# A change to a kernel

A Trainium2 kernel in raw Bass. Each change is traced through the code before it is run; then its result is given, and at the end why.

## The inputs

From the reference program:

~~~python
kernel_name = 'mk_macaron_d1_jaxref_r8_9a9d88'
~~~

The reference program's inputs, by name, type and shape:

~~~text
L0_attn_X: float32 [16, 256, 256]
L0_attn_Wq: float32 [256, 512]
L0_attn_Wk: float32 [256, 256]
L0_attn_Wv: float32 [256, 256]
L0_attn_Wo: float32 [512, 256]
L0_ffn_w_norm: float32 [256]
L0_ffn_w_router: float32 [256, 32]
L0_ffn_w_gate: float32 [32, 256, 176]
L0_ffn_w_up: float32 [32, 256, 176]
L0_ffn_w_down: float32 [32, 176, 256]
L0_ffn_sw_gate: float32 [256, 704]
L0_ffn_sw_up: float32 [256, 704]
L0_ffn_sw_down: float32 [704, 256]
L0_ffn_w_shared_gate: float32 [256, 1]
~~~

## The kernel

This version passes the check below. Parts that the changes do not touch are left out, as marked.

~~~python
from contextlib import ExitStack
import numpy as np
import concourse.bass as bass
from concourse import mybir
ACT = mybir.ActivationFunctionType
ALU = mybir.AluOpType
AX = mybir.AxisListType
F32 = mybir.dt.float32
F32R = mybir.dt.float32r
BF16 = mybir.dt.bfloat16
I32 = mybir.dt.int32
U32 = mybir.dt.uint32
NT = 32
NB = 8
D = 256
E = 32
F = 176
FS = 704
ROW = 264
TRASH = 4096
WEC = 1216
WSC = 1408
COST = {}
TABLES = {"silu": "silu", "es": "silu", "ex": "exp", "exp": "exp"}
OFF = {}
PRI = (10.0, 20.0, 60.0, 30.0, 15.0, 50.0, 52.0, 70.0)
class Queue:
    def __init__(self, name, sem, plan):
        self.name, self.sem, self.plan = name, sem, plan
        self.items, self.count, self.seen, self.clock, self.ready, self.table = [], 0, {}, 0.0, [], None
    def wait(self, keys):
        for key in keys:
            sem, value = self.plan.tokens[key]
            if self.seen.get(sem, 0) < value:
                self.items.append((sem, value))
                self.seen[sem] = value
    def put(self, build, sem, step, done, wait):
        self.items.append((build, sem, step))
    def __call__(self, builds, wait=(), done=None):
        self.wait(wait)
        builds = builds if isinstance(builds, list) else [builds]
        for build in builds[:-1]:
            self.put(build, None, 0, done, wait)
        self.plan.advance(self, wait, done)
        if done is None:
            self.put(builds[-1], None, 0, done, wait)
        else:
            self.count += 1
            self.plan.finish(done, self.sem, self.count, self.clock + 0.1)
            self.put(builds[-1], self.sem, 1, done, wait)
    def dma(self, build, wait, done, slot):
        self.wait(wait)
        slot[1] += 16
        self.plan.finish(done, slot[0], slot[1], self.plan.transfer(self, wait, done))
        self.put(build, slot[0], 16, done, wait)
    def when(self, builds, wait, done=None, pri=None):
        self.plan.step(self, lambda: self(builds, wait, done), wait, pri)
    def dma_when(self, build, wait, done, slot, pri=None):
        self.plan.step(self, lambda: self.dma(build, wait, done, slot), wait, pri)
    def emit(self, engine):
        for item in self.items:
            if len(item) == 2:
                engine.wait_ge(*item)
            else:
                build, sem, step = item
                ins = build(engine)
                if sem is not None:
                    ins.then_inc(sem, step)
def label(key):
    while isinstance(key, tuple):
        key = key[0]
    return key
class Plan:
    def __init__(self):
        self.tokens, self.time, self.held, self.blocked, self.lanes, self.fresh = {}, {}, {}, {}, {}, []
        self.queues, self.n, self.left, self.pri, self.now, self.bus = [], 0, 0, 50.0, 0.0, 0.0
    def advance(self, queue, wait, done):
        start = max([queue.clock, self.now] + [self.time[k] for k in wait])
        name = label(done)
        table = TABLES.get(name) if queue.name == "act" else None
        if table and table != queue.table:
            queue.table, start = table, start + 1.3
        queue.clock = start + (COST.get((queue.name, name), 0.5) if done is not None else 0.0)
    def transfer(self, queue, wait, done):
        start = max([queue.clock, self.now] + [self.time[k] for k in wait])
        if queue.name == "pool":
            queue.clock = start + 1.04
            return start + 3.2
        queue.clock = start + 0.48
        self.bus = max(self.bus, start + 1.13) + COST.get(("dma", label(done)), 1.0)
        return self.bus + 0.95
    def finish(self, key, sem, value, time):
        if key in self.tokens and key not in self.fresh:
            raise ValueError(f"{key} ends twice")
        self.tokens[key], self.time[key] = (sem, value), time
        self.fresh.append(key)
    def take(self, res):
        keys = self.held.get(res, [])
        if keys is None:
            raise ValueError(f"{res} is still in use at {self.now}")
        self.held[res] = None
        return keys
    def give(self, res, *keys):
        self.held[res] = list(keys)
    def free_at(self, res):
        keys = self.held.get(res, [])
        if keys is None or any(k not in self.time for k in keys):
            return None
        return max([self.time[k] for k in keys], default=0.0)
    def pick(self, *options):
        return min((t, n) for n, t in enumerate(self.free_at(o) for o in options) if t is not None)[1]
    def step(self, queue, fn, needs=(), pri=None, lane=None):
        self.n += 1
        self.left += 1
        s = (self.pri if pri is None else pri, self.n, queue, fn, list(needs), lane)
        if lane is not None:
            waiting = self.lanes.setdefault(lane, [])
            waiting.append(s)
            if len(waiting) > 1:
                return
        self.activate(s)
    def activate(self, s):
        for need in s[4]:
            if need[0] not in ("free", "any") and need not in self.tokens:
                self.blocked.setdefault(need, []).append(s)
                return
        s[2].ready.append(s)
    def due(self, s):
        time = 0.0
        for need in s[4]:
            if need[0] == "free":
                t = self.free_at(need[1])
            elif need[0] == "any":
                ts = sorted(t for t in map(self.free_at, need[2]) if t is not None)
                t = ts[need[1] - 1] if len(ts) >= need[1] else None
            else:
                t = self.time[need]
            if t is None:
                return None
            time = max(time, t)
        return time
    def run(self):
        while self.left:
            best = None
            for q in self.queues:
                for s in q.ready:
                    t = self.due(s)
                    if t is None:
                        continue
                    rank = (max(t, q.clock), s[0], s[1])
                    if best is None or rank < best[0]:
                        best = (rank, s)
            if best is None:
                for q in self.queues:
                    for s in q.ready[:12]:
                        print(q.name, s[0], s[3].__qualname__, [n for n in s[4] if n[0] in ("free", "any")])
                print({k: len(v) for k, v in list(self.blocked.items())[:30]})
                raise ValueError(f"{self.left} steps wait for each other")
            s = best[1]
            self.now, self.pri = best[0][0], s[0]
            s[2].ready.remove(s)
            self.left -= 1
            s[3]()
            if s[5] is not None:
                waiting = self.lanes[s[5]]
                waiting.pop(0)
                if waiting:
                    self.activate(waiting[0])
            fresh, self.fresh = self.fresh, []
            for key in fresh:
                for b in self.blocked.pop(key, ()):
                    self.activate(b)
def macaron_kernel(nc, X, ws, wsd, we, wr, wnorm, wqkv, wo, ident_d, iota_d, iotae_d, tri_d, cols_d,
                   sel_d, cs_d, out):
    top = ExitStack()
    bank = top.enter_context(nc.psum_tensor("banks", [128, 8, 512], F32))
    sem = lambda name: top.enter_context(nc.semaphore(name))
    plan = Plan()
    T, take, give = plan.tokens, plan.take, plan.give
    DS = {}
    PE, DVE, ACTQ, POOL, SP = plan.queues = [Queue(n, sem("done_" + n), plan) for n in
                                             ("pe", "dve", "act", "pool", "sp")]
    def slot(name):
        if name not in DS:
            DS[name] = [sem("dma_" + name), 0]
        return DS[name]
    def on(queue, *needs, pri=None, lane=None):
        return lambda fn: plan.step(queue, fn, needs, pri, lane)
    free = lambda *name: ("free", name)
    a_bank = lambda n, *banks: ("any", n, [("bank", b) for b in banks])
    def pick_bank(*banks):
        b = banks[plan.pick(*[("bank", b) for b in banks])]
        return b, take(("bank", b))
    dram = lambda name, shape: nc.dram_tensor("d_" + name, shape, F32, kind="Internal").ap()
    NF = 2
# ... lines 196 to 203 left out
    class Region:
        def __init__(self, base):
            self.base = self.at = base
        def __call__(self, name, shape, dt=F32):
            size = int(np.prod(shape[1:])) * (2 if dt == BF16 else 4)
            t = nc.alloc_sbuf_tensor_at(name, shape, dt, offset=self.at)
            self.at += (size + 31) // 32 * 32
            return t
    sb = Region((nc.sbuf_base + 31) // 32 * 32)
    ident = sb("ident", [128, 128])
# ... lines 214 to 230 left out
    base_a = sb.at
    hh.append(sb("hh1", [128, 2, 512], F32R))
    hl.append(sb("hl1", [128, 2, 512], F32R))
    so = [sb(f"so{i}", [128, D]) for i in range(4)]
    av = [sb(f"av{i}", [128, D]) for i in range(4)]
    base_b = sb.at
    ah = [sb(f"ah{i}", [128, 512], F32R) for i in range(3)]
    al = [sb(f"al{i}", [128, 512], F32R) for i in range(3)]
    base_c = sb.at
    xt = [sb(f"xt{i}", [128, 4, D]) for i in range(2)]
# ... lines 241 to 327 left out
    stagec = [sb(f"stagec{i}", [128, 128]) for i in range(2)]
    xt.append(sb("xt2", [128, 4, D]))
    rw.append(sb("rw2", [128, 4, ROW]))
    htf.append(sb("htf2", [128, 2, 512]))
    assert sb.at <= nc.sbuf_usable_end
    astage = Region(base_g)("astage", [128, 3072])
    def load(key, dst, src, name, wait=(), pri=0.0):
        SP.dma_when(lambda e: e.dma_start(dst, src), list(wait), key, slot(name), pri)
    def constants():
        def small():
            for dst, src in [(ident, ident_d), (stagec[0], iota_d), (iotae, iotae_d), (stagec[1], tri_d), (cols, cols_d)]:
                SP.dma(lambda e, dst=dst, src=src: e.dma_start(dst[:, :], src), [], "const", slot("const"))
            SP.dma(lambda e: e.dma_start(wrt[:, :, :].rearrange("p c n -> p (c n)"), wr), [], "const", slot("const"))
            SP.dma(lambda e: e.dma_start(wnb[:, :], wnorm.partition_broadcast(128)), [], "const", slot("const"))
# ... lines 342 to 362 left out
    def zero_rows(key, dst, n, width):
        src = zero[:, 0:width].unsqueeze(1).to_broadcast([128, n, width])
        SP.dma_when(lambda e: e.dma_start(dst.rearrange("(t p) d -> p t d", p=128), src), ["zero"], key, slot(key), 40.0)
    def rows4(dram_, b):
        return dram_[512 * b:512 * b + 512, :].rearrange("(j p) d -> p j d", p=128)
    def rows2(dram_, n):
        return dram_[256 * n:256 * n + 256, :].rearrange("(j p) d -> p j d", p=128)
    def rsqrt_steps(k, a_, y_, t_, last=None, wait=()):
        ai, yi = a_.bitcast(I32), y_.bitcast(I32)
        DVE.when(lambda e: e.tensor_scalar(yi, ai, 1, None, op0=ALU.logical_shift_right), [k("var")], k("yi"))
        DVE.when(lambda e: e.tensor_scalar(yi, yi, -1, 0x5F3759DF, op0=ALU.mult, op1=ALU.add), [k("yi")], k("y0"))
        for it in range(3):
            y = k(f"y{it}")
            o, w, d = (last or y_, list(wait), k("rstd")) if it == 2 else (y_, [], k(f"y{it + 1}"))
            DVE.when(lambda e: e.tensor_tensor(t_, y_, y_, op=ALU.mult), [y], k(f"sq{it}"))
            DVE.when(lambda e: e.scalar_tensor_tensor(t_, t_, -0.5, a_, op0=ALU.mult, op1=ALU.mult), [k(f"sq{it}")],
                     k(f"sh{it}"))
            DVE.when(lambda e, o=o: e.scalar_tensor_tensor(o, t_, 1.5, y_, op0=ALU.add, op1=ALU.mult),
                     [k(f"sh{it}")] + w, d)
    def pre(f, b, x_dram, pri):
        i = b % len(xt)
        X_, W_, H_, S_ = xt[i], rw[i], htf[i], sc[i]
# ... lines 385 to 387 left out
        given = lambda name, *keys: give(name + (f,), *keys)
        stage_ = lambda queue, name, *needs: on(queue, *needs, pri=pri, lane=(name, f))
        ready = [] if f == 0 else [("x2d", 2 * b), ("x2d", 2 * b + 1)]
        @on(SP, fr("xt", i), *ready, pri=pri if f or b > 1 else (-1.0, 0.15)[b], lane=("load_x", f))
        def load_x():
            SP.dma(lambda e: e.dma_start(X_[:, :, :], rows4(x_dram, b)), taken("xt", i) + ready, k("x"),
                   slot(f"x{i}"))
        @stage_(DVE, "stats", k("x"), fr("stat"))
        def stats():
            DVE([lambda e, j=j: e.bn_stats(st[:, j, :], X_[:, j, :]) for j in range(4)], [k("x")] + taken("stat"),
                k("st"))
            DVE.when([lambda e, j=j: e.bn_aggr(mv[:, j, :], st[:, j, :]) for j in range(4)], [k("st")], k("mv"))
            DVE.when([lambda e: e.tensor_scalar(a8[:, 0, :], mv[:, :, 1], 1e-5, None, op0=ALU.add),
                      lambda e: e.tensor_scalar(a8[:, 1, :], mv[:, :, 1], 1.0 + 1e-6, 1e-11, op0=ALU.mult,
                                                op1=ALU.add)], [k("mv")], k("var"))
            rsqrt_steps(k, a8[:, :, :], y8[:, :, :], t8[:, :, :])
        @stage_(DVE, "coefficients", fr("sc", i), fr("rw", i), k("rstd"))
        def coefficients():
            w, w_rw = taken("sc", i), taken("rw", i)
            DVE([lambda e: e.tensor_tensor(t8[:, :, :], y8[:, :, :], mv[:, :, 0].unsqueeze(1).to_broadcast([128, 2, 4]),
                                           op=ALU.mult),
                 lambda e: e.tensor_copy(S_[:, 0, :], y8[:, 1, :]),
                 lambda e: e.tensor_scalar(S_[:, 2, :], y8[:, 0, :], 0.5, 1.0, op0=ALU.mult, op1=ALU.add)],
                [k("rstd")] + w, k("mr"))
            DVE.when([lambda e: e.tensor_scalar(S_[:, 1, :], t8[:, 1, :], -1.0, None, op0=ALU.mult),
                      lambda e: e.tensor_scalar(S_[:, 3, :], t8[:, 0, :], -0.5, None, op0=ALU.mult)], [k("mr")],
                     k("sc"))
            given(("stat",), k("sc"))
            for j in range(4):
                POOL.when(lambda e, j=j: e.tensor_scalar(W_[:, j, 0:D], X_[:, j, :], S_[:, 0, j:j + 1],
                                                         S_[:, 1, j:j + 1], op0=ALU.mult, op1=ALU.add),
                          [k("sc")] + w_rw, k(("hn", j)), pri)
                POOL.when(lambda e, j=j: e.tensor_tensor(W_[:, j, 0:D], W_[:, j, 0:D], wnb[:, :], op=ALU.mult),
                          [k(("hn", j)), "const"], k(("h", j)), pri)
            for j in range(4):
                POOL.when(lambda e, j=j: e.tensor_scalar(X_[:, j, :], X_[:, j, :], S_[:, 2, j:j + 1],
                                                         S_[:, 3, j:j + 1], op0=ALU.mult, op1=ALU.add),
                          [k(("hn", j))], k(("res", j)), pri + 0.5)
            res = [k(("res", j)) for j in range(4)]
# ... lines 427 to 445 left out
        def router():
            (bk, w), wl_ = pick_bank(5, 6, 7), taken("lg")
            PE([lambda e, c=c, q=64 * (j % 2), m=128 * (j // 2), j=j: e.matmul(
                bank[q:q + 64, bk, m:m + 128], wrt[:, c, :], H_[:, c, 128 * j:128 * j + 128],
                start=(c == 0), stop=(c == 1)) for j0 in (0, 2) for c in range(2) for j in (j0, j0 + 1)],
               [k(("htf", 0)), k(("htf", 1))] + w, k("lgT"))
            given(("htf", i), k("lgT"), *([k("ht")] if b else [("hl", f, 0, 0), ("hl", f, 0, 1)]))
            ACTQ.when(lambda e: e.activation(lg[:, :], bank[:, bk, 0:256], ACT.Copy), [k("lgT")] + wl_, k("lg"))
            give(("bank", bk), k("lg"))
        @stage_(PE, "logits", a_bank(1, 5, 6, 7), fr("pr"), fr("rs"), k("lg"))
        def logits():
            (bk, w), wr_, wp = pick_bank(5, 6, 7), taken("rs"), taken("pr")
            L4 = bank[:, bk, 0:256].rearrange("p (j n) -> p j n", j=4)
            LE = L4[:, :, 0:32]
            PE([lambda e, h=h: e.transpose(bank[:, bk, 128 * h:128 * h + 128], lg[:, 128 * h:128 * h + 128],
                                           ident[:, :]) for h in range(2)], [k("lg")] + w, k("lgt"))
            given(("lg",), k("lgt"))
            DVE.when(lambda e: e.tensor_reduce(mx[:, :], LE, axis=AX.X, op=ALU.max), [k("lgt")] + wp, k("mx"))
            DVE.when(lambda e: e.tensor_tensor(pr[:, :, :], LE, over(mx[:, :]), op=ALU.subtract), [k("mx")], k("ls"))
            ACTQ.when([lambda e: e.activation(rs[:, :], L4[:, :, 32], ACT.Tanh, scale=0.5),
                       lambda e: e.activation(pr[:, :, :], pr[:, :, :], ACT.Exp)], [k("ls")] + wr_, k("ex"))
            give(("bank", bk), k("ex"))
# ... lines 468 to 501 left out
        def positions():
# ... lines 503 to 519 left out
            for h in range(2):
                DVE.when(lambda e, h=h: e.tensor_tensor(
                    am[:, 8 * h:8 * h + 8, :], iota[:, :].unsqueeze(1).to_broadcast([128, 8, 128]),
                    pk[:, 2 * h:2 * h + 2, :].rearrange("p j k -> p (j k)").unsqueeze(2).to_broadcast([128, 8, 128]),
                    op=ALU.is_equal), [k("pk"), "tri"], k(("am", h)))
        before = [("list", f, b - 1)] if b else []
        @stage_(PE, "slots", a_bank(1, 5, 6, 7), k(("am", 0)), k(("am", 1)), k("ohx"), *(before or [fr("lst")]))
        def slots_():
            bk, w = pick_bank(5, 6, 7)
            PE([lambda e, jk=jk, j=jk // 4, r=jk % 4: e.matmul(
                bank[:, bk, 0:64], am[:, jk, :], ohx[:, :, j, r, :], start=(jk == 0), stop=(jk == 15))
                for jk in range(16)], [k(("am", 0)), k(("am", 1)), k("ohx")] + w, k("lst"))
            given(("ohx",), k("lst"))
            flat = lst[:, :, :].rearrange("p a n -> p (a n)")
            if b == 0:
                DVE.when(lambda e: e.tensor_copy(flat, bank[:, bk, 0:64]), [k("lst")] + taken("lst"), k("list"))
            else:
                DVE.when(lambda e: e.tensor_tensor(flat, bank[:, bk, 0:64], flat, op=ALU.add), [k("lst")] + before,
                         k("list"))
            give(("bank", bk), k("list"))
    def indices(f, pri):
        k = lambda name: (name, f)
        @on(DVE, ("list", f, NB - 1), free("idx", f), pri=pri)
        def _():
            DVE([lambda e: e.tensor_scalar(ixa[:, :], lst[:, 0, :], 0.0, cols[:, 1:2], op0=ALU.is_equal, op1=ALU.mult),
                 lambda e: e.scalar_tensor_tensor(ixb[:, :], lst[:, 1, :], 128.0, lst[:, 0, :], op0=ALU.mult,
                                                  op1=ALU.add)], [("list", f, NB - 1)] + take(("idx", f)), k("ixb"))
            DVE.when(lambda e: e.scalar_tensor_tensor(idx[:, :], ixb[:, :], -1.0, ixa[:, :], op0=ALU.add,
                                                      op1=ALU.add), [k("ixb")], k("idx"))
    complete = set()
    def shared(f, sink, pri, quick):
        one = lambda fn, *a: (lambda: fn(*a))
        wah, w3 = {}, {}
        def products(b, p, col, name, cont):
            n, w = pick_bank(0, 1, 2)
            i, piece = b % 2, min(p // 2, 2)
            PE([lambda e, wt=wt, x=x, c=c, m=m: e.matmul(
                bank[:, n, :], wt[:, c, col:col + 128], x[i][:, c, :], start=(m == 0), stop=(m == 5))
                for m, (wt, x, c) in enumerate([(wt, x, c) for wt, x in ((wsh, hh), (wsl, hh), (wsh, hl))
                                                for c in range(2)])],
               [("hl", f, b, 0), ("hl", f, b, 1), ("wsl", piece)] + w, (name, f, b, p))
            if cont:
                give(("hh", f, i), (name, f, b, p))
            return n
        def gate(b, p):
            i = p % 2
            k = lambda name: (name, f, b, p)
            S_ = sa[i]
            n = products(b, p, 256 * p, "gate", p == 5)
            w = take(("sa", i))
            wah[b, p] = take(("ah", f, (6 * b + p) % 3))
            rows = 128 if p < 5 else 64
            ACTQ.when(lambda e: e.activation(S_[0:rows, :], bank[0:rows, n, :], ACT.Silu), [k("gate")] + w, k("silu"),
                      quick)
            if p < 5:
                give(("bank", n), k("silu"))
            else:
                finish_pair(b, p, n)
        def up(b, p):
            finish_pair(b, p, products(b, p, 256 * p + 128, "up", False))
        def finish_pair(b, p, n):
            i, s3 = p % 2, (6 * b + p) % 3
            k = lambda name: (name, f, b, p)
            S_, H3, L3 = sa[i], ah[s3], al[s3]
            if p < 5:
                DVE.when(lambda e: e.tensor_tensor(S_[:, :], S_[:, :], bank[:, n, :], op=ALU.mult),
                         [k("up"), k("silu")], k("a"), quick)
            else:
                DVE.when(lambda e: e.tensor_tensor(S_[0:64, :], S_[0:64, :], bank[64:128, n, :], op=ALU.mult),
                         [k("silu")], k("a"), quick)
            give(("bank", n), k("a"))
            rows = 128 if p < 5 else 64
            ACTQ.when(lambda e: e.activation(H3[0:rows, :], S_[0:rows, :], ACT.Copy), [k("a")] + wah[b, p], k("ah"), quick)
            if p < 5:
                DVE.when(lambda e: e.tensor_tensor(L3[:, :], S_[:, :], H3[:, :], op=ALU.subtract), [k("ah")], k("al"),
                         quick)
            else:
                DVE.when(lambda e: e.tensor_tensor(H3[64:128, :], S_[0:64, :], H3[0:64, :], op=ALU.subtract),
                         [k("ah")], k("al"), quick)
            give(("sa", i), k("al"))
        def down(b, p):
            s3 = (6 * b + p) % 3
            H3, L3 = ah[s3], al[s3]
            if p == 0:
                w3[b] = take(("bank", 3)) + take(("bank", 4))
            builds = []
            for j in range(4):
                o = bank[:, 3 + j // 2, 256 * (j % 2):256 * (j % 2) + 256]
                tok = slice(128 * j, 128 * j + 128)
                if p < 5:
                    terms = [(H3[:, tok], wdh[:, p, :]), (H3[:, tok], wdl[:, p, :]), (L3[:, tok], wdh[:, p, :])]
                else:
                    terms = [(H3[:, tok], wdh[:, 5, :]), (H3[0:64, tok], wdl[0:64, 5, :])]
                for m, (a, wt) in enumerate(terms):
                    builds.append(lambda e, a=a, wt=wt, o=o, first=(p == 0 and m == 0 and j % 2 == 0),
                                  last=(p == 5 and m == 1): e.matmul(o, a, wt, start=first, stop=last,
                                                                     skip_group_check=True))
            w = [("al", f, b, p), ("wdl", p // 3)] + (w3[b] if p == 0 else [])
            half = len(builds) // 2
            PE(builds[:half], w, ("down", f, b, p, 1))
            PE(builds[half:], w, ("down", f, b, p, 3))
            give(("ah", f, s3), ("down", f, b, p, 3))
            if p == 3 and plan.time.get(("adds", f), 1e9) < plan.now:
                complete.add((f, b))
                for j in range(4):
                    fetch_routed(4 * b + j, j)
            if p == 5:
                for j in range(4):
                    evacuate(b, j)
        def fetch_routed(t, j):
            @on(SP, ("free", ("av", f, j)), ("adds", f), pri=pri)
            def _():
                SP.dma(lambda e: e.dma_start(av[j][:, :], acc_d[f][128 * t:128 * t + 128, :]),
                       [("adds", f)] + take(("av", f, j)), ("av", f, t), slot(f"av{j}"))
        def evacuate(b, j):
# ... lines 635 to 637 left out
            if (f, b) in complete:
                DVE.when(lambda e: e.scalar_tensor_tensor(so[j][:, :], o, sg[:, t:t + 1], av[j][:, :], op0=ALU.mult,
                                                          op1=ALU.add), w + [("av", f, t)], ("so", f, t), quick)
                give(("av", f, j), ("so", f, t))
            else:
                ACTQ.when(lambda e: e.activation(so[j][:, :], o, ACT.Copy, scale=sg[:, t:t + 1]), w, ("so", f, t),
                          quick)
            if j % 2:
                give(("bank", 3 + j // 2), ("so", f, t - 1), ("so", f, t))
            if j == 3:
                give(("sg", b), *[("so", f, 4 * b + x) for x in range(4)])
            dst = (sink if (f, b) in complete else sh_d[f])[128 * t:128 * t + 128, :]
            SP.dma_when(lambda e: e.dma_start(dst, so[j][:, :]), [("so", f, t)], ("sh", f, t), slot(f"so{j}"))
            give(("so", f, j), ("sh", f, t))
        def prep(b):
            i = b % 2
            w = take(("hh", f, i))
            for c in range(2):
                src, ready = (hf, ("hf", f, b)) if b else (htf[0], (("htf", c), f, b))
                ACTQ.when(lambda e, c=c, src=src: e.activation(hh[i][:, c, :], src[:, c, :], ACT.Copy), [ready] + w,
                          ("hh", f, b, c), quick)
                (POOL if b else DVE).when(
                    lambda e, c=c, src=src: e.tensor_tensor(hl[i][:, c, :], src[:, c, :], hh[i][:, c, :],
                                                            op=ALU.subtract), [("hh", f, b, c)], ("hl", f, b, c),
                    quick)
            if b:
                SP.dma(lambda e: e.dma_start(hf[:, :, :].rearrange("p c n -> p (c n)"), ht_d[f][b]),
                       [("ht", f, b)] + take(("hf",)), ("hf", f, b), slot("hf"))
                give(("hf",), ("hl", f, b, 0), ("hl", f, b, 1))
        def add_down(b, p):
            needs = [("al", f, b, p), ("wdl", p // 3)]
            if p == 0:
                needs += [free("bank", 3), free("bank", 4)]
            if p == 5:
                needs += [free("so", f, j) for j in range(4)]
            plan.step(PE, one(down, b, p), needs, pri, ("shared", f))
        todo = [(b, p) for b in range(NB) for p in range(6)]
        for b in range(NB):
            plan.step(SP, one(prep, b), [free("hh", f, b % 2)] + ([("ht", f, b), free("hf")] if b else []), pri - 30.0, ("prep", f))
        for n, (b, p) in enumerate(todo):
            common = [("hl", f, b, 0), ("hl", f, b, 1), a_bank(1, 0, 1, 2)]
            plan.step(PE, one(gate, b, p), common + [("wsl", min(p // 2, 2)), free("sa", p % 2), free("ah", f, n % 3)], pri, ("shared", f))
            if p < 5:
                plan.step(PE, one(up, b, p), common, pri, ("shared", f))
            if n >= 2:
                add_down(*todo[n - 2])
        for bp in todo[-2:]:
            add_down(*bp)
    def experts(f, pri):
        PART = ((0, 704), (704, WEC))
        def expert(e):
# ... lines 689 to 692 left out
            given = lambda name, *keys: give(name + (f,), *keys)
            stage_ = lambda queue, name, *needs: on(queue, *needs, pri=pri + 0.1 * e, lane=(name, f))
            def weights(n):
                lo, hi = PART[n]
                @stage_(SP, f"fetch_w{n}", fr("wf", i, n))
                def fetch_w():
                    SP.dma(lambda q: q.dma_start(wf[i][:, lo:hi], we[e][:, lo:hi]), taken("wf", i, n), k(f"wf{n}"),
                           slot(f"wf{i}_{n}"))
                @stage_(ACTQ, f"split_w{n}", fr("wh", i, n), k(f"wf{n}"))
                def split_w():
                    ACTQ(lambda q: q.activation(wh[i][:, lo:hi], wf[i][:, lo:hi], ACT.Copy),
                         [k(f"wf{n}")] + taken("wh", i, n), k(f"wh{n}"))
                    DVE.when(lambda q: q.tensor_tensor(wl[i][:, lo:hi], wf[i][:, lo:hi], wh[i][:, lo:hi],
                                                       op=ALU.subtract), [k(f"wh{n}")], k(f"wl{n}"))
                    given(("wf", i, n), k(f"wl{n}"))
            weights(0)
            weights(1)
            deps = [("rows", f, b) for b in range(NB)] + [f"z_rows{f}"]
            @stage_(POOL, "fetch_g", fr("gr", g), ("idx", f), *deps)
            def fetch_g():
                POOL.dma(lambda q: q.indirect_dma_start(gr[g][:, :], None, rows_d[f],
                                                        bass.IndirectOffsetOnAxis(ap=idx[:, e:e + 1], axis=0)),
                         [("idx", f)] + deps + taken("gr", g), k("gr"), slot(f"gr{g}"))
            @stage_(PE, "rows_T", a_bank(1, 5, 6, 7), k("gr"), fr("gh", i))
            def rows_T():
                (bk, w), wg = pick_bank(5, 6, 7), taken("gh", i)
                PE([lambda q, c=c: q.transpose(bank[:, bk, 128 * c:128 * c + 128], gr[g][:, 128 * c:128 * c + 128],
                                               ident[:, :]) for c in range(2)], [k("gr")] + w, k("gT"))
                ACTQ.when(lambda q: q.activation(gh[i][:, :], bank[:, bk, 0:256], ACT.Copy), [k("gT")] + wg, k("gh"))
                DVE.when(lambda q: q.tensor_tensor(gl[i][:, :], bank[:, bk, 0:256], gh[i][:, :], op=ALU.subtract),
                         [k("gh")], k("gl"))
                give(("bank", bk), k("gl"))
            @stage_(DVE, "weight", k("gr"), fr("w1", y), fr("w4", i))
            def weight():
                ww = taken("w1", y) + taken("w4", i)
                DVE(lambda q: q.scalar_tensor_tensor(w4[i][:, :], gr[g][:, 256:260], float(e), gr[g][:, 260:264],
                                                     op0=ALU.is_equal, op1=ALU.mult), [k("gr")] + ww, k("w4"))
                DVE.when(lambda q: q.tensor_reduce(w1[y][:, :], w4[i][:, :], axis=AX.X, op=ALU.add), [k("w4")],
                         k("w1"))
                given(("w4", i), k("w1"))
                given(("gr", g), k("w4"), k("gT"))
# ... lines 734 to 748 left out
            def act_T():
# ... lines 750 to 757 left out
                DVE.when([lambda q: q.tensor_tensor(el[i][:, :], bank[:, bk, 256:384], eh[i][:, 0:128],
                                                    op=ALU.subtract),
                          lambda q: q.tensor_tensor(eh[i][64:112, 128:256], bank[0:48, bk, 384:512],
                                                    eh[i][0:48, 128:256], op=ALU.subtract)], [k("eh")], k("el"))
                give(("bank", bk), k("el"))
            @stage_(PE, "down", a_bank(1, 5, 6, 7), k("el"), k("wl1"), k("w1"), fr("ye", y))
            def down():
                (bk, w), wy = pick_bank(5, 6, 7), taken("ye", y)
                terms = [(eh[i][:, 0:128], wh[i][:, 704:960]), (eh[i][:, 0:128], wl[i][:, 704:960]),
                         (el[i][:, :], wh[i][:, 704:960]), (eh[i][0:112, 128:256], wh[i][0:112, 960:1216]),
                         (eh[i][0:48, 128:256], wl[i][0:48, 960:1216])]
                PE([lambda q, a=a, wt=wt, m=m: q.matmul(bank[:, bk, 0:256], a, wt, start=(m == 0), stop=(m == 4))
                    for m, (a, wt) in enumerate(terms)], [k("el"), k("wl1")] + w, k("y"))
                given(("eh", i), k("y"))
                given(("wh", i, 1), k("y"))
                ACTQ.when(lambda q: q.activation(ye[y][:, :], bank[:, bk, 0:256], ACT.Copy, scale=w1[y][:, :]),
                          [k("y"), k("w1")] + wy, k("ye"))
                give(("bank", bk), k("ye"))
                given(("w1", y), k("ye"))
            wait = [k("ye")] + ([("add", f, e - 1)] if e else [("acc", f, b) for b in range(NB)] + [f"z_acc{f}"])
            @stage_(POOL, "scatter", *wait)
            def scatter():
                POOL.dma(lambda q: q.indirect_dma_start(
                    acc_d[f], bass.IndirectOffsetOnAxis(ap=idx[:, e:e + 1], axis=0), ye[y][:, :], None,
                    compute_op=ALU.add), wait, ("adds", f) if e == E - 1 else k("add"), slot("add"))
                given(("ye", y), ("adds", f) if e == E - 1 else k("add"))
        for i in range(2):
            @on(DVE, free("eh", i, f), pri=pri - 1.0)
            def _(i=i):
                DVE(lambda q: q.memset(eh[i][32:64, 128:256].bitcast(F32), 0.0), take(("eh", i, f)), ("gap", f, i))
                give(("eh", i, f), ("gap", f, i))
        for e in range(E):
            expert(e)
    def combine(f, b, sink, pri):
        i = b % len(xt)
        A_, B_ = xt[i], htf[i]
        B4 = B_[:, :, :].rearrange("p c (j n) -> p (c j) n", n=D)
        @on(SP, ("adds", f), free("xt", i, f), free("htf", i, f), *[("sh", f, 4 * b + j) for j in range(4)], pri=pri,
            lane=("combine", f))
        def _():
            if (f, b) in complete:
                return
            SP.dma(lambda e: e.dma_start(B4, rows4(sh_d[f], b)), [("sh", f, 4 * b + j) for j in range(4)]
                   + take(("htf", i, f)), ("cb", f, b), slot(f"cb{i}"))
# ... lines 802 to 809 left out
    SCALE = 1.0 / (16.0 * 50.0)
    def split_weights(name, key, lo, hi, h_, l_, wait, pri):
        hv, lv = (x[:, :, :].rearrange("p c n -> p (c n)") for x in (h_, l_))
        ACTQ.when(lambda e: e.activation(hv, astage[:, lo:hi], ACT.Copy), [name] + wait, key + "h", pri)
        DVE.when(lambda e: e.tensor_tensor(lv, astage[:, lo:hi], hv, op=ALU.subtract), [key + "h"], key + "l", pri)
    def attention_constants():
        load("wqkv", astage[:, 0:2048], wqkv, "wqkv", [("wsl", n) for n in range(3)] + [("wdl", n) for n in range(2)]
# ... lines 817 to 823 left out
        DVE.when([lambda e, g=g: e.memset(onec[:, g, g:g + 1], 1.0) for g in range(2)], ["onec0"], "onec", 40.0)
        split_weights("wqkv", "wq", 0, 2048, wqh, wql,
                      [("list", 0, NB - 1)] + [(x, 0, b) for x in ("rows", "acc") for b in range(NB)]
                      + [("ht", 0, b) for b in range(1, NB)] + [("hl", 0, 0, 0), ("hl", 0, 0, 1)],
                      15.0)
    def attention(pri0):
# ... lines 830 to 832 left out
        def batch(n, pri):
# ... lines 834 to 837 left out
            M_ = nm2[i]
            @stage_(SP, "fetch", any_of("xa", len(xa)), free("ax", i), ("adds", 0), ("sh", 0, 2 * n), ("sh", 0, 2 * n + 1))
            def fetch():
                ix = own["xa", n] = pick("xa", len(xa))
                X_ = xa[ix]
# ... lines 843 to 854 left out
            def norm():
                w = take(("hn",)) + take(("astat",))
                X_ = xa[own["xa", n]]
                @on(DVE, k("xs"))
                def _():
                    DVE([lambda e, j=j: e.bn_stats(ast[:, j, :], X_[:, j, :]) for j in range(2)], [k("xs")] + w,
                        k("ast"))
# ... lines 862 to 887 left out
            PASS = [(0, 0), (1, 0), (0, 1)]
            W_ = (wqh, wql)
            SIX = [(m, a, b, c) for m, (a, b, c) in enumerate([(a, b, c) for a, b in PASS for c in range(2)])]
            @stage_(PE, "value", a_bank(1, 5, 6, 7), any_of("vv", len(vv)), k("hl"), "wql", p=0.03)
            def value():
                bk, wb = pick_bank(5, 6, 7)
                iv = own["vv", n] = pick("vv", len(vv))
                wv, X3 = take(("vv", iv)), hts[own["ht", n]]
                PE([lambda e, t=t, m=m, a=a, b=b, c=c: e.matmul(
                    bank[:, bk, 256 * t:256 * t + 256], X3[b][:, c, 128 * t:128 * t + 128],
                    W_[a][:, c, 768:1024], start=(m == 0), stop=(m == 5)) for t in range(2) for m, a, b, c in SIX],
                   [k("hl"), "wql"] + wb, k("vp"))
                ACTQ.when(lambda e: e.activation(vv[iv][:, :, :], bank[:, bk, :].rearrange("p (t n) -> p t n", t=2),
                                                 ACT.Copy), [k("vp")] + wv, k("v"))
                give(("bank", bk), k("v"))
            def unit(u):
                k = lambda name: (name, n, u)
                @stage_(PE, "unit", a_bank(1, 5, 6, 7), ("hl", n), "wql", p=0.01)
                def _():
# ... lines 907 to 911 left out
                    P_ = bank[:, bk, :].rearrange("p (h n) -> p h n", h=2)
                    cos, sin = cs[:, 0, :], cs[:, 1, :]
                    @on(DVE, free("t2"), any_of("t1", 2), k("qp"), "cs")
                    def _():
# ... lines 916 to 927 left out
                        def _():
                            iq = pick("qhl", len(qhl))
                            Q_ = qhl[iq]
                            DVE(lambda e: e.tensor_copy(Q_[:, 0, :, :], T1[:, :, :]), [k("rot")] + take(("qhl", iq)),
                                k("qh"))
                            DVE.when(lambda e: e.tensor_tensor(Q_[:, 1, :, :], T1[:, :, :], Q_[:, 0, :, :],
                                                               op=ALU.subtract), [k("qh")], k("ql"))
                            dst = qk_d[i][u].rearrange("(l h p n) -> p l h n", l=2, h=2, p=128)
                            SP.dma_when(lambda e: e.dma_start(dst, Q_[:, :, :, :].bitcast(F32)),
                                        [k("ql")] + take(("qk", i, u)), k("qk"), slot(f"qk{iq}"))
                            give(("qhl", iq), k("qk"))
# ... lines 939 to 948 left out
                def stack():
                    w = take((name, j))
                    for lo, hi, a, b in parts:
                        SP.dma(lambda e, lo=lo, hi=hi, a=a, b=b: e.dma_start(
                            dst[lo:hi, :, :].rearrange("p h n -> p (h n)").bitcast(F32), src[a:b, :]),
                            [("qk", n, u)] + w, ("stk", n, u), slot(f"{name}{j}"))
                    give(("qk", i, u), ("stk", n, u))
            for u in (2, 0, 1):
                unit(u)
            def head_pair(m):
# ... lines 959 to 1004 left out
                def pv():
                    iv = own["vv", n]
                    V_ = vv[iv]
# ... lines 1008 to 1044 left out
            def sums_out():
                w = take(("smd", i))
                for g in range(2):
                    SP.dma(lambda e, g=g: e.dma_start(sm_d[i][g], sm[g:128:32, :]), [("sm", n)] + w, ("smd", n),
                           slot("smd"))
                give(("sm",), ("smd", n))
            @stage_(SP, "sums_in", ("smd", n), free("rc", i), p=-1.0)
            def sums_in():
                SP.dma(lambda e: e.dma_start(rc[i][:, :], sm_d[i].rearrange("g j (a b) -> (g j a) b", b=32)),
                       [("smd", n)] + take(("rc", i)), ("rcl", n), slot(f"rcl{i}"))
                give(("smd", i), ("rcl", n))
            @stage_(DVE, "recip", ("rcl", n), free("rhl", i), p=-1.0)
            def recip():
                w = take(("rhl", i))
                DVE(lambda e: e.reciprocal(rc[i][:, :], rc[i][:, :]), [("rcl", n)], ("rc", n))
                DVE.when(lambda e: e.tensor_copy(rhl[i][:, 0, :], rc[i][:, :]), [("rc", n)] + w, ("rh", n))
                DVE.when(lambda e: e.tensor_tensor(rhl[i][:, 1, :], rc[i][:, :], rhl[i][:, 0, :], op=ALU.subtract),
                         [("rh", n)], ("rl", n))
                give(("rc", i), ("rl", n))
            @stage_(SP, "recip_out", ("rl", n), free("rcd", i), p=-1.0)
            def recip_out():
                SP.dma(lambda e: e.dma_start(rc_d[i].rearrange("l (p b) -> p l b", p=128),
                                             rhl[i][:, :, :].bitcast(F32)), [("rl", n)] + take(("rcd", i)),
                       ("rcd", n), slot(f"rcd{i}"))
                give(("rhl", i), ("rcd", n))
            @stage_(SP, "recip_in", ("rcd", n), free("rcb"), p=-1.0)
            def recip_in():
                SP.dma(lambda e: e.dma_start(rcb[:, :].bitcast(F32), rc_d[i].rearrange("l (r q) -> (l r) q", q=512)),
                       [("rcd", n)] + take(("rcb",)), ("rcb", n), slot("rcb"))
                give(("rcd", i), ("rcb", n))
                give(("rcb",), ("bc", n, 1))
            def scale_y(g):
                k = lambda name: (name, n, g)
                Y_ = yu[i][g]
                @stage_(PE, "scale_y", ("rcb", n), ("yu", n, g), "selr", a_bank(1, 5, 6, 7), free("yh", g), p=-1.0)
                def _():
                    (bk, w), wh_ = pick_bank(5, 6, 7), take(("yh", g))
                    PE(lambda e: e.matmul(bank[:, bk, :], selr[:, g, :], rcb[:, :], start=True, stop=True),
                       [("rcb", n), "selr"] + w, k("bc"))
                    DVE.when(lambda e: e.tensor_tensor(Y_[:, :], Y_[:, :], bank[:, bk, :], op=ALU.mult),
                             [k("bc"), k("yu")], k("yn"))
                    give(("bank", bk), k("yn"))
                    ACTQ.when(lambda e: e.activation(yh[g][:, :], Y_[:, :], ACT.Copy), [k("yn")] + wh_, k("yh"))
                    DVE.when(lambda e: e.tensor_tensor(yl[g][:, :], Y_[:, :], yh[g][:, :], op=ALU.subtract),
                             [k("yh")], k("yl"))
                    give(("yu", i, g), k("yl"))
# ... lines 1091 to 1093 left out
            def project():
# ... lines 1095 to 1097 left out
                X_ = xa[ix]
# ... lines 1099 to 1116 left out
    def reserve(names, *keys):
        for name in names:
            give(name, *keys)
# ... lines 1120 to 1154 left out
        def _(e):
            PE.emit(e)
        @block.vector
        def _(e):
            DVE.emit(e)
        @block.scalar
        def _(e):
            ACTQ.emit(e)
        @block.gpsimd
        def _(e):
            POOL.emit(e)
        @block.sync
        def _(e):
            SP.emit(e)
            for s, value in DS.values():
                e.wait_ge(s, value)
# ... lines 1171 to 1215 left out
_OUTS = [((16, 256, 256), "float32")]
def kernel(**inputs):
# ... lines 1218 to 1221 left out
    for name, a in layouts(inputs).items():
        a = np.ascontiguousarray(a)
        arrays[f"in_{name}_dram"] = a
        args.append(nc.dram_tensor(f"in_{name}_dram", a.shape, mybir.dt.from_np(a.dtype), kind="ExternalInput").ap())
    o = nc.dram_tensor("out_0_dram", (4096, D), F32, kind="ExternalOutput").ap()
# ... lines 1227 to 1230 left out
~~~

## The check

Each version is built for the chip and then run in the instruction-level simulator with its race detector on. The run must end, and the outputs must be finite and agree with the reference within bounds. A version can fail by a data race, a semaphore race, a deadlock, NaN or inf, wrong values, a read of memory that it has not written, or a refusal by the build. The simulator fills memory that was never written with NaN and refuses most reads of bytes that still belong to an earlier tile.

## Change 1, to the kernel above

~~~diff
--- before.py
+++ after.py
@@ -55,6 +55,11 @@
         self.put(build, slot[0], 16, done, wait)
     def when(self, builds, wait, done=None, pri=None):
         self.plan.step(self, lambda: self(builds, wait, done), wait, pri)
+    def or_(self, other):
+        def when(builds, wait, done=None, pri=None):
+            step = lambda: self.plan.chosen(builds, wait, done)
+            self.plan.step((self, other), step, wait, pri)
+        return when
     def dma_when(self, build, wait, done, slot, pri=None):
         self.plan.step(self, lambda: self.dma(build, wait, done, slot), wait, pri)
     def emit(self, engine):
@@ -112,7 +117,8 @@
     def step(self, queue, fn, needs=(), pri=None, lane=None):
         self.n += 1
         self.left += 1
-        s = (self.pri if pri is None else pri, self.n, queue, fn, list(needs), lane)
+        queues = queue if isinstance(queue, tuple) else (queue,)
+        s = (self.pri if pri is None else pri, self.n, queues, fn, list(needs), lane)
         if lane is not None:
             waiting = self.lanes.setdefault(lane, [])
             waiting.append(s)
@@ -124,7 +130,8 @@
             if need[0] not in ("free", "any") and need not in self.tokens:
                 self.blocked.setdefault(need, []).append(s)
                 return
-        s[2].ready.append(s)
+        for q in s[2]:
+            q.ready.append(s)
     def due(self, s):
         time = 0.0
         for need in s[4]:
@@ -149,16 +156,17 @@
                         continue
                     rank = (max(t, q.clock), s[0], s[1])
                     if best is None or rank < best[0]:
-                        best = (rank, s)
+                        best = (rank, s, q)
             if best is None:
                 for q in self.queues:
                     for s in q.ready[:12]:
                         print(q.name, s[0], s[3].__qualname__, [n for n in s[4] if n[0] in ("free", "any")])
                 print({k: len(v) for k, v in list(self.blocked.items())[:30]})
                 raise ValueError(f"{self.left} steps wait for each other")
-            s = best[1]
+            s, self.chosen = best[1:]
             self.now, self.pri = best[0][0], s[0]
-            s[2].ready.remove(s)
+            for q in s[2]:
+                q.ready.remove(s)
             self.left -= 1
             s[3]()
             if s[5] is not None:
@@ -546,6 +554,7 @@
                                                   op1=ALU.add)], [("list", f, NB - 1)] + take(("idx", f)), k("ixb"))
             DVE.when(lambda e: e.scalar_tensor_tensor(idx[:, :], ixb[:, :], -1.0, ixa[:, :], op0=ALU.add,
                                                       op1=ALU.add), [k("ixb")], k("idx"))
+    spare = DVE.or_(POOL)
     complete = set()
     def shared(f, sink, pri, quick):
         one = lambda fn, *a: (lambda: fn(*a))
@@ -591,8 +600,8 @@
             rows = 128 if p < 5 else 64
             ACTQ.when(lambda e: e.activation(H3[0:rows, :], S_[0:rows, :], ACT.Copy), [k("a")] + wah[b, p], k("ah"), quick)
             if p < 5:
-                DVE.when(lambda e: e.tensor_tensor(L3[:, :], S_[:, :], H3[:, :], op=ALU.subtract), [k("ah")], k("al"),
-                         quick)
+                spare(lambda e: e.tensor_tensor(L3[:, :], S_[:, :], H3[:, :], op=ALU.subtract), [k("ah")], k("al"),
+                      quick)
             else:
                 DVE.when(lambda e: e.tensor_tensor(H3[64:128, :], S_[0:64, :], H3[0:64, :], op=ALU.subtract),
                          [k("ah")], k("al"), quick)
@@ -656,7 +665,7 @@
                 src, ready = (hf, ("hf", f, b)) if b else (htf[0], (("htf", c), f, b))
                 ACTQ.when(lambda e, c=c, src=src: e.activation(hh[i][:, c, :], src[:, c, :], ACT.Copy), [ready] + w,
                           ("hh", f, b, c), quick)
-                (POOL if b else DVE).when(
+                (spare if b else DVE.when)(
                     lambda e, c=c, src=src: e.tensor_tensor(hl[i][:, c, :], src[:, c, :], hh[i][:, c, :],
                                                             op=ALU.subtract), [("hh", f, b, c)], ("hl", f, b, c),
                     quick)
~~~

### Trace

1. Diff in order.
 - `Queue.or_` adds a closure `when(builds, wait, done, pri)` that plans one step for two queues. It touches no buffer.
 - `Plan.step` stores `queues`, a tuple, as `s[2]`.
 - `Plan.activate` appends the step to every queue of `s[2]`.
 - `Plan.run` keeps `(rank, s, q)`, sets `self.chosen`, and removes the step from every queue.
 - `spare = DVE.or_(POOL)` is a new name in `macaron_kernel`.
 - `finish_pair`, p < 5: the subtract into `al[s3]` moves from DVE to DVE or POOL. It reads `sa[i]` and `ah[s3]`; its token is `("al", f, b, p)`.
 - `prep`, b > 0: the subtract into `hl[i][:, c, :]` moves from POOL to DVE or POOL. It reads `hf` and `hh[i]`; its token is `("hl", f, b, c)`.
 - No allocation, shape or semaphore is added.

2. `or_`: `step = lambda: self.plan.chosen(builds, wait, done)`. Is `chosen` set before it is read? `run` executes `s, self.chosen = best[1:]` before `s[3]()`, and the lambda is called only by `s[3]()`. `best` is a triple, so `best[1:]` gives two values. `chosen` is a `Queue`, whose `__call__(self, builds, wait=(), done=None)` takes the arguments in that order. `other` is a `Queue` too. A `chosen` overwritten by a later step does no harm, because the call happens within the same trip of the loop.

3. `step`: could an ordinary queue be misread? `queue if isinstance(queue, tuple) else (queue,)`; `Queue` is a plain class, so a single queue becomes a one-element tuple. `activate` and `run` both iterate over `s[2]`, and no printed line still uses `s[2]` as a queue.

4. `run` with one step in two ready lists. Could it be issued twice? After selection, `for q in s[2]: q.ready.remove(s)` takes it out of both, and `self.left -= 1` runs once per step, matching one `self.left += 1`. `remove` compares tuples: an equal priority falls to `self.n`, which is unique, so the comparison never removes another step. The loop variable `q` is reused only after the scan has ended. A tie of ranks keeps the first queue met, since `rank < best[0]` is strict; `plan.queues` has DVE before POOL. The comparison covers the rank alone, so `s` and `q` are never compared.

5. Tokens. Suppose `("al", 0, 0, 0)` goes to POOL when POOL's count is 7. `self.count += 1` makes it 8, `finish(done, self.sem, 8, ...)` records `(done_pool, 8)`, and `put` attaches a step of 1 to that same instruction. A consumer looks up `self.plan.tokens[key]`, so PE waits on `done_pool >= 8`. Does any printed consumer presume DVE? `Queue.wait` keeps `seen` per semaphore, not per label, so the moved token gives its own wait. Each `done_x` semaphore is still incremented by compute on one engine only.

6. `al` write, (b, p) = (0, 0): s3 = 0, i = 0. The first chain is ACT `silu` into `sa[0]`; DVE `a` waits `up`, `silu` and writes `sa[0]`; ACT `ah` waits `a` and writes `ah[0]`; then `spare` waits `k("ah")`. Is the POOL read of `sa[0]` ordered after the DVE write? ACT waited on DVE's completion count before its copy, and POOL waits on that copy's completion. Both inputs are covered.

7. Reuse of `al[0]`: n = 3, (0, 3), again s3 = 0. `wah[b, p] = take(("ah", f, 0))` holds `("down", 0, 0, 0, 3)`. The ACT copy waits `[k("a")] + wah[b, p]`, so it follows PE's second half of the down products, and `spare` follows that copy. PE's down waited `("al", f, b, p)`, so the earlier writer, on either engine, is also finished. This closes read-write and write-write hazards even where n = 0 went to POOL and n = 3 goes to DVE.

8. Reuse of `sa[0]`: p = 2. `give(("sa", i), k("al"))` and the gate need `free("sa", p % 2)`, which `free_at` refuses until the `al` token has a time. `w = take(("sa", i))` is then in the wait of the ACT `silu`. A late POOL read therefore finishes before the overwrite, and DVE `a` waits on `silu`.

9. The last trips. b = 7, p = 4: n = 46, s3 = 1, sa[0]; down waits `("al", f, 7, 4)`. p = 5 keeps DVE and writes `H3[64:128]` after `ah`, whose ACT copy waited for the slot's previous down. Its predecessor's `al` on POOL is different memory, and in any case PE waited for it.

10. `hl` write, b = 1, i = 1. ACT copies c = 0 and 1, each waiting `("hf", f, 1)` plus `w = take(("hh", f, 1))`; `spare` waits `("hh", f, 1, c)`. For b = 3, `w` is `("gate", f, 1, 5)`, given by `products` when `cont` is true. Is this the last read of `hl[1]`? No up step exists at p = 5, and the shared lane keeps all earlier products before it on PE, whose matmuls complete in order. c = 0 may go to DVE and c = 1 to POOL: do consumers wait on both? The product lists both `("hl", f, b, 0)` and `("hl", f, b, 1)`. b = 7 is the same chain with `w` from b = 5.

11. `hf` reload: `give(("hf",), ("hl", f, b, 0), ("hl", f, b, 1))`, then `take(("hf",))` in the SP DMA wait, with `free("hf")` as a need. Both halves' readers are awaited, whichever semaphore each uses. The reader itself is ordered after the load through the ACT copy that waited on `("hf", f, b)`.

12. Operand legality. GpSimd cannot touch PSUM; do the moved subtracts use it? `al` and `hl` are `sb` allocations, `ah`, `hh` likewise. `hf` is a DMA destination, which PSUM cannot be. `sa[i]` is declared in lines left out, but DVE `a` already combines it with a `bank` operand: under the Trainium skill's PSUM page VectorE may take only one tensor input from PSUM, so `sa` is taken as SBUF. Subtract on POOL with an F32R output existed for `hl`. All operands of the moved work start at partition 0, so no DVE instruction with inputs in different quadrants appears.

13. Pool neighbours. The GPSIMD page of the Trainium skill warns that consecutive Pool instructions do not order the Q7 cores. Does a new Pool instruction read what a prior one wrote? `al` reads ACT and DVE data, and `hl` reads DMA and ACT data, so no dependence of that kind is added. Scatter and gather DMAs list their own waits.

14. Planning deadlock. A step is called only when all its `needs` have tokens, and the emitted lists follow that one order, so every wait names an instruction emitted earlier in it; no cycle can form between queues. A wait-for-each-other error can come from a resource never given; the change removes no `give`. A cost missing for `("pool", "al")` falls back to 0.5, which alters the estimate and with it the planned order.

15. A changed plan may alter `complete` in `down`. `fetch_routed` needs `free("av", f, j)` and evacuation waits `("av", f, t)`, so the choice stays consistent there; parts of evacuate and combine are left out. The `reserve` calls between phases are also left out, and their keys for `al`, `sa` and `hl` memory cannot be checked. For the printed part, PE's downs wait on every `al`, and the `sh` tokens follow those downs.

16. Weighing. Nothing found fails. The riskiest new access is POOL reading `sa[i]` against the next `silu`; `give(("sa", i), k("al"))` with `w` in the ACT wait closes it. What remains is an unseen phase change relying on DVE or POOL order. The forecast is that the check is met.

Verdict before the run: it passes the check (chance of passing: 88 in 100).

### Result

The version passed the check.

## Why change 1 passed

A near version failed with a data race:

~~~text
RaceCondition: Serialization hazard (Pool instruction with Q7 core 4 writing SBUF partitions 64-79 then Pool instruction with Q7 core 0 writing SBUF partitions 64-79): the earlier instruction is Pool instruction #95 and engine Pool is only synchronized with Pool instructions through #94 when the current instruction issues; two Q7 cores both reading, or both writing, the same 16 SBUF partitions at the same time can corrupt data and hang the Pool engine (seen on trn2 hardware). Make the Pool engine wait for the earlier instruction's completion before it issues the current one.
Earlier instruction:
[cut]
~~~

From that version to this one:

~~~diff
--- before.py
+++ after.py
@@ -604,6 +604,6 @@
                       quick)
             else:
-                spare(lambda e: e.tensor_tensor(H3[64:128, :], S_[0:64, :], H3[0:64, :], op=ALU.subtract),
-                      [k("ah")], k("al"), quick)
+                DVE.when(lambda e: e.tensor_tensor(H3[64:128, :], S_[0:64, :], H3[0:64, :], op=ALU.subtract),
+                         [k("ah")], k("al"), quick)
             give(("sa", i), k("al"))
         def down(b, p):
~~~

The easiest place to break is the p = 5 half of `finish_pair`. Its subtract writes `H3[64:128, :]` from inputs at partitions 0 to 63. The change leaves it on `DVE.when` and gives `spare` only operands with all 128 partitions from 0: `L3`, `S_`, `H3` in full, and `hl`, `hf`, `hh` as `[:, c, :]`.

On Pool the Q7 cores are counted from the start partition of the operand. In a full-height write, core 4 writes partitions 64-79. In a write to `H3[64:128, :]`, core 0 writes them. Two cores may then write the same 16 partitions together, since program order does not join them; the message states this hazard, and the GPSIMD page of the Trainium skill says consecutive Pool instructions are no barrier.

The near version differs only by `spare` on that subtract. Its message names core 4 then core 0, both writing partitions 64-79, with Pool instruction #95 not waited for. The later one is likely the p = 5 subtract. Its wait on `k("ah")` covers its data, not the preceding Pool instruction.

For the two moved subtracts each core keeps the same 16 partitions. Their data is ordered by `k("ah")`, `("hh", f, b, c)`, and `wah` or `w` on the ACT copies. `run` removes a chosen step from both ready lists, so it is issued once.

On a chip. No chip run of this version is shown, and a pass in the simulator leaves that open.

The trace in hindsight. The forecast was right. Steps 6 to 8, 10 and 11 close the data hazards, and steps 2 to 5 the planner and its tokens. Step 9 notes that p = 5 "keeps DVE", and step 12 that the moved operands start at partition 0, but neither ties this to the Q7 cores. Step 13 asks only whether a Pool instruction reads what a prior one wrote; two cores writing the same 16 partitions was not considered, so the riskiest place was missed. The `reserve` keys of step 15 and parts of evacuation and combine rest on left-out lines; the pass settles them for the simulated run only. The declaration of `sa` was inferred in step 12.

To carry over. When elementwise work may move to Pool, compare the start partition of each operand with those of neighbouring Pool instructions: a different start can give the same 16 partitions to another Q7 core, and waits on the data alone need not order the two.
